# Direct-block one-hot matrices moved into the d1 weight region and built inside the edge loop, with the d1 weight load split in two

A Trainium2 kernel in raw Bass, reviewed for correctness before it was run.

## The reference

~~~python
import numpy as np
import jax
import jax.numpy as jnp
def _softmax(x, axis=-1):
    return jax.nn.softmax(x, axis=axis)
def _gelu(x):
    return jax.nn.gelu(x, approximate=True)
def _silu(x):
    return jax.nn.silu(x)
def _sigmoid(x):
    return jax.nn.sigmoid(x)
def _layernorm(x, axis=-1, eps=1e-05):
    m = jnp.mean(x, axis=axis, keepdims=True)
    v = jnp.var(x, axis=axis, keepdims=True)
    return (x - m) / jnp.sqrt(v + eps)
def _scatter_add(tgt, idx, src, axis=0):
    return tgt.at[idx].add(src)
def _segment_sum(src, seg, n):
    return jax.ops.segment_sum(src, seg, n)
kernel_name = 'mk_gnn_resnorm_d2_gnn_r32_e8f6f0'
def setup_inputs(seed: int=0):
    np.random.seed(seed)
    _w = jnp.asarray
    def _rec_inputs():
        import jax
        import jax.numpy as jnp
        _gk = jax.random.key(seed)
        x = -0.0002928 + 1 * jax.random.normal(jax.random.fold_in(_gk, 1), (512, 256), jnp.float32)
        src = jax.random.randint(jax.random.fold_in(_gk, 2), (16384,), 0, 512, jnp.int32)
        dst = jnp.minimum((512 * jax.random.uniform(jax.random.fold_in(_gk, 3), (16384,)) ** 2.0).astype(jnp.int32), 16383)
        _o = jnp.argsort(dst, stable=True)
        src = src[_o]
        dst = dst[_o]
        edge_attr_512 = -9.86303e-05 + 0.999976 * jax.random.normal(jax.random.fold_in(_gk, 11), (16384, 512), jnp.float32)
        return (x, src, dst, edge_attr_512)
    x, src, dst, edge_attr_512 = _rec_inputs()
    def _L0_gnn_setup():
        import jax, jax.numpy as jnp
        import numpy as np
        N_NODES = 512
        LN_EPS = 1e-05
        SCALE = 30.0
        def _layer_norm(x, g, b):
            mu = jnp.mean(x, axis=-1, keepdims=True)
            var = jnp.mean(jnp.square(x - mu), axis=-1, keepdims=True)
            return (x - mu) * jax.lax.rsqrt(var + LN_EPS) * g + b
        key = jax.random.key(seed)
        ks = jax.random.split(key, 20)
        N, E, H, EIN, D = (512, 16384, 256, 512, 1024)
        def lin(k, fan_in, fan_out):
            k1, k2 = jax.random.split(k)
            lim = 1.0 / np.sqrt(fan_in)
            w = jax.random.uniform(k1, (fan_in, fan_out), jnp.float32, -lim, lim)
            b = jax.random.uniform(k2, (fan_out,), jnp.float32, -lim, lim)
            return (w, b)
        h_V = jax.random.normal(ks[0], (N, H), jnp.float32)
        h_E = jax.random.normal(ks[1], (E, EIN), jnp.float32)
        edge_idx = jax.random.randint(ks[2], (2, E), 0, N, jnp.int64)
        m0_w, m0_b = lin(ks[3], EIN, H)
        m1_w, m1_b = lin(ks[4], H, H)
        m2_w, m2_b = lin(ks[5], H, H)
        d0_w, d0_b = lin(ks[6], H, D)
        d1_w, d1_b = lin(ks[7], D, D)
        d2_w, d2_b = lin(ks[8], D, H)
        ln1_g = jnp.ones((H,), jnp.float32)
        ln1_b = jnp.zeros((H,), jnp.float32)
        ln2_g = jnp.ones((H,), jnp.float32)
        ln2_b = jnp.zeros((H,), jnp.float32)
        return dict(h_V=h_V, h_E=h_E, edge_idx=edge_idx, m0_w=m0_w, m0_b=m0_b, m1_w=m1_w, m1_b=m1_b, m2_w=m2_w, m2_b=m2_b, d0_w=d0_w, d0_b=d0_b, d1_w=d1_w, d1_b=d1_b, d2_w=d2_w, d2_b=d2_b, ln1_g=ln1_g, ln1_b=ln1_b, ln2_g=ln2_g, ln2_b=ln2_b)
    _L0_gnn_all = _L0_gnn_setup()
    _L0_gnn_in = {k: v for k, v in _L0_gnn_all.items() if k in ('m0_w', 'm0_b', 'm1_w', 'm1_b', 'm2_w', 'm2_b', 'd0_w', 'd0_b', 'd1_w', 'd1_b', 'd2_w', 'd2_b', 'ln1_g', 'ln1_b', 'ln2_g', 'ln2_b')}
    del _L0_gnn_all
    def _L1_gnn_setup():
        import jax, jax.numpy as jnp
        import numpy as np
        N_NODES = 3125
        N_EDGES = 9375
        D_MODEL = 256
        N_HEADS = 8
        D_HEAD = D_MODEL // N_HEADS
        def _layernorm(x, w, b, eps=1e-05):
            mu = jnp.mean(x, axis=-1, keepdims=True)
            var = jnp.var(x, axis=-1, keepdims=True)
            return (x - mu) * jax.lax.rsqrt(var + eps) * w + b
        key = jax.random.key(seed)
        ks = jax.random.split(key, 16)
        d, h = (D_MODEL, D_MODEL)
        s = 1.0 / np.sqrt(d)
        inp = {'x': jax.random.normal(ks[0], (N_NODES, d), dtype=jnp.float32), 'edge_index': jax.random.randint(ks[1], (2, N_EDGES), 0, N_NODES, dtype=jnp.int64), 'Wq': jax.random.normal(ks[2], (d, d), dtype=jnp.float32) * s, 'Wk': jax.random.normal(ks[3], (d, d), dtype=jnp.float32) * s, 'Wv': jax.random.normal(ks[4], (d, d), dtype=jnp.float32) * s, 'O_w': jax.random.normal(ks[5], (d, d), dtype=jnp.float32) * s, 'O_b': jnp.zeros((d,), dtype=jnp.float32), 'ln1_w': jnp.ones((d,), dtype=jnp.float32), 'ln1_b': jnp.zeros((d,), dtype=jnp.float32), 'f1_w': jax.random.normal(ks[6], (d, 2 * d), dtype=jnp.float32) * s, 'f1_b': jnp.zeros((2 * d,), dtype=jnp.float32), 'f2_w': jax.random.normal(ks[7], (2 * d, d), dtype=jnp.float32) / np.sqrt(2 * d), 'f2_b': jnp.zeros((d,), dtype=jnp.float32), 'ln2_w': jnp.ones((d,), dtype=jnp.float32), 'ln2_b': jnp.zeros((d,), dtype=jnp.float32), 'gru_w_ih': jax.random.normal(ks[8], (d, 3 * h), dtype=jnp.float32) * s, 'gru_w_hh': jax.random.normal(ks[9], (h, 3 * h), dtype=jnp.float32) * s, 'gru_b_ih': jnp.zeros((3 * h,), dtype=jnp.float32), 'gru_b_hh': jnp.zeros((3 * h,), dtype=jnp.float32)}
        return inp
    _L1_gnn_all = _L1_gnn_setup()
    _L1_gnn_in = {k: v for k, v in _L1_gnn_all.items() if k in ('Wq', 'Wk', 'Wv', 'O_w', 'O_b', 'ln1_w', 'ln1_b', 'f1_w', 'f1_b', 'f2_w', 'f2_b', 'ln2_w', 'ln2_b', 'gru_w_ih', 'gru_w_hh', 'gru_b_ih', 'gru_b_hh')}
    del _L1_gnn_all
    return {'x': x, 'src': src, 'dst': dst, 'edge_attr_512': edge_attr_512, 'L0_gnn_m0_w': _L0_gnn_in['m0_w'], 'L0_gnn_m0_b': _L0_gnn_in['m0_b'], 'L0_gnn_m1_w': _L0_gnn_in['m1_w'], 'L0_gnn_m1_b': _L0_gnn_in['m1_b'], 'L0_gnn_m2_w': _L0_gnn_in['m2_w'], 'L0_gnn_m2_b': _L0_gnn_in['m2_b'], 'L0_gnn_d0_w': _L0_gnn_in['d0_w'], 'L0_gnn_d0_b': _L0_gnn_in['d0_b'], 'L0_gnn_d1_w': _L0_gnn_in['d1_w'], 'L0_gnn_d1_b': _L0_gnn_in['d1_b'], 'L0_gnn_d2_w': _L0_gnn_in['d2_w'], 'L0_gnn_d2_b': _L0_gnn_in['d2_b'], 'L0_gnn_ln1_g': _L0_gnn_in['ln1_g'], 'L0_gnn_ln1_b': _L0_gnn_in['ln1_b'], 'L0_gnn_ln2_g': _L0_gnn_in['ln2_g'], 'L0_gnn_ln2_b': _L0_gnn_in['ln2_b'], 'L1_gnn_Wq': _L1_gnn_in['Wq'], 'L1_gnn_Wk': _L1_gnn_in['Wk'], 'L1_gnn_Wv': _L1_gnn_in['Wv'], 'L1_gnn_O_w': _L1_gnn_in['O_w'], 'L1_gnn_O_b': _L1_gnn_in['O_b'], 'L1_gnn_ln1_w': _L1_gnn_in['ln1_w'], 'L1_gnn_ln1_b': _L1_gnn_in['ln1_b'], 'L1_gnn_f1_w': _L1_gnn_in['f1_w'], 'L1_gnn_f1_b': _L1_gnn_in['f1_b'], 'L1_gnn_f2_w': _L1_gnn_in['f2_w'], 'L1_gnn_f2_b': _L1_gnn_in['f2_b'], 'L1_gnn_ln2_w': _L1_gnn_in['ln2_w'], 'L1_gnn_ln2_b': _L1_gnn_in['ln2_b'], 'L1_gnn_gru_w_ih': _L1_gnn_in['gru_w_ih'], 'L1_gnn_gru_w_hh': _L1_gnn_in['gru_w_hh'], 'L1_gnn_gru_b_ih': _L1_gnn_in['gru_b_ih'], 'L1_gnn_gru_b_hh': _L1_gnn_in['gru_b_hh']}
def reference(x, src, dst, edge_attr_512, L0_gnn_m0_w, L0_gnn_m0_b, L0_gnn_m1_w, L0_gnn_m1_b, L0_gnn_m2_w, L0_gnn_m2_b, L0_gnn_d0_w, L0_gnn_d0_b, L0_gnn_d1_w, L0_gnn_d1_b, L0_gnn_d2_w, L0_gnn_d2_b, L0_gnn_ln1_g, L0_gnn_ln1_b, L0_gnn_ln2_g, L0_gnn_ln2_b, L1_gnn_Wq, L1_gnn_Wk, L1_gnn_Wv, L1_gnn_O_w, L1_gnn_O_b, L1_gnn_ln1_w, L1_gnn_ln1_b, L1_gnn_f1_w, L1_gnn_f1_b, L1_gnn_f2_w, L1_gnn_f2_b, L1_gnn_ln2_w, L1_gnn_ln2_b, L1_gnn_gru_w_ih, L1_gnn_gru_w_hh, L1_gnn_gru_b_ih, L1_gnn_gru_b_hh):
    import jax
    import jax.numpy as jnp
    def _L0_gnn_ref(h_V, h_E, edge_idx, m0_w, m0_b, m1_w, m1_b, m2_w, m2_b, d0_w, d0_b, d1_w, d1_b, d2_w, d2_b, ln1_g, ln1_b, ln2_g, ln2_b):
        import jax, jax.numpy as jnp
        import numpy as np
        N_NODES = 512
        LN_EPS = 1e-05
        SCALE = 30.0
        def _layer_norm(x, g, b):
            mu = jnp.mean(x, axis=-1, keepdims=True)
            var = jnp.mean(jnp.square(x - mu), axis=-1, keepdims=True)
            return (x - mu) * jax.lax.rsqrt(var + LN_EPS) * g + b
        gelu = lambda x: jax.nn.gelu(x, approximate=False)
        src_idx = edge_idx[0]
        m = gelu(h_E @ m0_w + m0_b)
        m = gelu(m @ m1_w + m1_b)
        m = gelu(m @ m2_w + m2_b)
        dh = jax.ops.segment_sum(m, src_idx, num_segments=N_NODES) / SCALE
        h = _layer_norm(h_V + dh, ln1_g, ln1_b)
        d = gelu(h @ d0_w + d0_b)
        d = gelu(d @ d1_w + d1_b)
        d = d @ d2_w + d2_b
        return _layer_norm(h + d, ln2_g, ln2_b)
    def _L1_gnn_ref(x, edge_index, Wq, Wk, Wv, O_w, O_b, ln1_w, ln1_b, f1_w, f1_b, f2_w, f2_b, ln2_w, ln2_b, gru_w_ih, gru_w_hh, gru_b_ih, gru_b_hh):
        import jax, jax.numpy as jnp
        import numpy as np
        N_NODES = 3125
        N_EDGES = 9375
        D_MODEL = 256
        N_HEADS = 8
        D_HEAD = D_MODEL // N_HEADS
        def _layernorm(x, w, b, eps=1e-05):
            mu = jnp.mean(x, axis=-1, keepdims=True)
            var = jnp.var(x, axis=-1, keepdims=True)
            return (x - mu) * jax.lax.rsqrt(var + eps) * w + b
        N = x.shape[0]
        H, D = (N_HEADS, D_HEAD)
        Q = (x @ Wq).reshape(N, H, D)
        K = (x @ Wk).reshape(N, H, D)
        V = (x @ Wv).reshape(N, H, D)
        score = jnp.einsum('nhd,ngd->nhg', Q, K) / np.sqrt(D)
        score = jax.nn.softmax(score, axis=-1)
        x1 = jnp.einsum('nhg,ngd->nhd', score, V).reshape(N, H * D)
        src, dst = (edge_index[0], edge_index[1])
        msg = x1[dst] * x1[src]
        attn_out = jax.ops.segment_sum(msg, dst, num_segments=N)
        h = attn_out @ O_w + O_b
        h = x + h
        h = _layernorm(h, ln1_w, ln1_b)
        ffn = jax.nn.relu(h @ f1_w + f1_b) @ f2_w + f2_b
        h = _layernorm(h + ffn, ln2_w, ln2_b)
        gi = h @ gru_w_ih + gru_b_ih
        gh = h @ gru_w_hh + gru_b_hh
        gi_r, gi_z, gi_n = jnp.split(gi, 3, axis=-1)
        gh_r, gh_z, gh_n = jnp.split(gh, 3, axis=-1)
        r = jax.nn.sigmoid(gi_r + gh_r)
        z = jax.nn.sigmoid(gi_z + gh_z)
        n = jnp.tanh(gi_n + r * gh_n)
        return (1.0 - z) * n + z * h
    edge_index = jnp.stack([src, dst])
    x = _layernorm(x + _L0_gnn_ref(x, edge_attr_512, edge_index, L0_gnn_m0_w, L0_gnn_m0_b, L0_gnn_m1_w, L0_gnn_m1_b, L0_gnn_m2_w, L0_gnn_m2_b, L0_gnn_d0_w, L0_gnn_d0_b, L0_gnn_d1_w, L0_gnn_d1_b, L0_gnn_d2_w, L0_gnn_d2_b, L0_gnn_ln1_g, L0_gnn_ln1_b, L0_gnn_ln2_g, L0_gnn_ln2_b), axis=-1)
    x = _layernorm(x + _L1_gnn_ref(x, edge_index, L1_gnn_Wq, L1_gnn_Wk, L1_gnn_Wv, L1_gnn_O_w, L1_gnn_O_b, L1_gnn_ln1_w, L1_gnn_ln1_b, L1_gnn_f1_w, L1_gnn_f1_b, L1_gnn_f2_w, L1_gnn_f2_b, L1_gnn_ln2_w, L1_gnn_ln2_b, L1_gnn_gru_w_ih, L1_gnn_gru_w_hh, L1_gnn_gru_b_ih, L1_gnn_gru_b_hh), axis=-1)
    return x
_drawn_inputs = setup_inputs
def setup_inputs(seed=0):
    import zlib
    import numpy as np
    out = dict(_drawn_inputs(seed))
    spreads = {'L0_gnn_ln1_g': (1.0, 0.2),
     'L0_gnn_ln1_b': (0.0, 0.1),
     'L0_gnn_ln2_g': (1.0, 0.2),
     'L0_gnn_ln2_b': (0.0, 0.1),
     'L1_gnn_O_b': (0.0, 0.456),
     'L1_gnn_ln1_w': (1.0, 0.2),
     'L1_gnn_ln1_b': (0.0, 0.1),
     'L1_gnn_f1_b': (0.0, 0.1),
     'L1_gnn_f2_b': (0.0, 0.1),
     'L1_gnn_ln2_w': (1.0, 0.2),
     'L1_gnn_ln2_b': (0.0, 0.1),
     'L1_gnn_gru_b_ih': (0.0, 0.1),
     'L1_gnn_gru_b_hh': (0.0, 0.35)}
    factors = {'edge_attr_512': 8.0,
     'L0_gnn_m0_w': 8.0,
     'L0_gnn_m0_b': 64.0,
     'L0_gnn_m1_w': 5.062,
     'L0_gnn_m1_b': 64.0,
     'L0_gnn_m2_w': 4.636,
     'L0_gnn_m2_b': 123.085,
     'L0_gnn_d0_b': 8.0,
     'L0_gnn_d1_b': 8.0,
     'L0_gnn_d2_b': 3.146}
    for name, (base, spread) in spreads.items():
        noise = np.random.default_rng([zlib.crc32(name.encode()), seed]).standard_normal(out[name].shape)
        drawn = base * np.exp(spread * noise) if base else spread * noise
        out[name] = jnp.asarray(drawn.astype(out[name].dtype))
    for name, factor in factors.items():
        out[name] = (out[name] * factor).astype(out[name].dtype)
    return out
~~~

## The kernel before

This version passed the check below.

Parts that the change does not touch are left out, as marked.

~~~python
from contextlib import ExitStack
import concourse.bass as bass
from concourse import mybir
F32 = mybir.dt.float32
F32R = mybir.dt.float32r
BF16 = mybir.dt.bfloat16
FP16 = mybir.dt.float16
I32 = mybir.dt.int32
ALU = mybir.AluOpType
ACT = mybir.ActivationFunctionType
AX_X = mybir.AxisListType.X
P = 128
N = 512
H = 256
E = 16384
EIN = 512
D = 1024
HEADS = 8
DH = H // HEADS
BLK = 512
TB = BLK // P
NBLK = E // BLK
KE = EIN // P
KH = H // P
KD = D // P
NC = N // P
LN_EPS = 1e-5
PACK_BITS = 12
DIRECT = (NBLK - 2, NBLK - 1)
SORT_BLOCKS = (4,) * 6 + (3,) * 2
SORTS = len(SORT_BLOCKS)
SORT_FIRST = tuple(sum(SORT_BLOCKS[:s]) for s in range(SORTS))
COLS_SORT = max(SORT_BLOCKS) * TB
TILES = COLS_SORT + NC - 1
CHUNK = 5
SORT_TILES = tuple(n * TB + NC - 1 for n in SORT_BLOCKS)
CHUNKS = [(s, c, min(CHUNK, SORT_TILES[s] - c * CHUNK)) for s in range(SORTS) for c in range(-(-SORT_TILES[s] // CHUNK))]
NQ = len(CHUNKS)
COUNT_AFTER = (6, 13, 20, 26)
COUNTS = len(COUNT_AFTER) + 1
ROW = H + 3
COLS = {}
_at = 0
for _name, _n in (("m0_b", KH), ("m1_b", KH), ("ln1_g", KH), ("ln1_b", KH), ("d0_b", KD), ("d1_b", KD),
                  ("t_ln1_w", KH), ("t_ln1_b", KH), ("f1_b", 4), ("t_ln2_w", KH), ("t_ln2_b", KH)):
    COLS[_name] = (_at, _n)
    _at += _n
NCOLS = _at
ROWS = {}
_at = 0
for _name, _n in (("ln1_g", H), ("ln1_b", H), ("d2_b", H), ("ln2_g", H), ("ln2_b", H), ("O_b", H),
# ... lines 52 to 55 left out
NROWS = _at
def gnn_kernel(nc, x_rows_d, edges_d, src_d, dst_d, w0_d, w1_d, w2_d, m2b_d, cols_d, rows_d, d0_d, d1_d, d2_d,
               wqk_d, wv_d, wo_d, f1_d, f2_d, wih_d, whh_d, out_d):
    ctx = ExitStack()
    with ctx:
        mem = [ctx]
        def sb(name, shape, dt=F32):
            return mem[0].enter_context(nc.sbuf_tensor(name, shape, dt))
        def sem(name):
            return ctx.enter_context(nc.semaphore(name))
# ... lines 66 to 69 left out
        ident = sb("ident", [P, P])
        place_mem = ExitStack()
        mem[0] = place_mem
        iota_i = sb("iota_i", [P, N], I32)
        src_i = sb("src_i", [P, E // P], I32)
# ... lines 75 to 78 left out
        all_ones = sb("all_ones", [P, P], BF16)
        group_n = sb("group_n", [P, NC, SORTS])
        group_i = sb("group_i", [P, NC, SORTS], I32)
        group_at = sb("group_at", [P, NC, SORTS])
        sort_row = sb("sort_row", [P, SORTS])
        group_row = sb("group_row", [P, NC, SORTS])
        tile_no = sb("tile_no", [P, SORTS, TB, CHUNK])
        tile_past = sb("tile_past", [P, 3, SORTS, TB, CHUNK])
        rank = sb("rank", [P, NC, SORTS, COLS_SORT])
        place_f = sb("place_f", [P, SORTS * COLS_SORT])
        place_mem.close()
        mem[0] = ctx
        d1_w = sb("d1_w", [P, KD, D])
        edge_mem = ExitStack()
        mem[0] = edge_mem
        w_raw = sb("w_raw", [P, (KE + 2 * KH) * H])
        w_hi_mem = ExitStack()
        mem[0] = w_hi_mem
        w_hi = sb("w_hi", [P, (KE + 2 * KH) * H], F32R)
        w_hi_mem.close()
        mem[0] = edge_mem
        w_hi_free = sb("w_hi_free", [P, (KE + 2 * KH) * H], I32)
        w_lo = sb("w_lo", [P, (KE + 2 * KH) * H], F32R)
        m2b = sb("m2b", [P, H])
        x_raw_mem = ExitStack()
        mem[0] = x_raw_mem
        x_raw = sb("x_raw", [P, 2, KE, BLK])
        x_raw_mem.close()
        mem[0] = edge_mem
        x_free = sb("x_free", [P, 2, KE, BLK], F32R)
        x_hi = sb("x_hi", [P, 2, KE, BLK], F32R)
        x_lo = sb("x_lo", [P, 2, KE, BLK], F32R)
        m_out = sb("m_out", [P, KH, BLK])
        m0_hi = sb("m0_hi", [P, KH, BLK], F32R)
# ... lines 113 to 115 left out
        m2_in = sb("m2_in", [P, 2, 2 * H])
        m2 = sb("m2", [P, 2, TB, ROW])
        sorted_raw = sb("sorted_raw", [P, 2, CHUNK, ROW])
        sorted_hi = sb("sorted_hi", [P, 2, CHUNK, H], F32R)
        sorted_lo = sb("sorted_lo", [P, 2, CHUNK, H], F32R)
        src_hot = sb("src_hot", [P, 2, CHUNK, P], F32R)
        pack_hot = sb("pack_hot", [P, 2, CHUNK, 2 * P], F32R)
        iota = sb("iota", [P, N], FP16)
        no_edge = sb("no_edge", [P, ROW])
        edge_id = sb("edge_id", [P, E // P, ROW - H])
        no_weight = sb("no_weight", [P, P], FP16)
        tile_group = sb("tile_group", [P, SORTS, TB, CHUNK], I32)
        place = sb("place", [P, SORTS * COLS_SORT], I32)
        direct_src = sb("direct_src", [P, len(DIRECT) * TB])
        packed, packed_last = (w_raw[:, at:at + 2 * N].bitcast(I32).rearrange("p (r n) -> p r n", r=2) for at in (0, 2 * N))
        def flat(x, par):
            return x[:, par].rearrange("p k e -> p (k e)")
        HALF_X = KE * BLK // 2
        direct_hot = [flat(x_hi, 0), flat(x_free, 1)]
        direct_pack = [flat(x_lo, 0)[:, i * HALF_X:(i + 1) * HALF_X] for i in range(2)]
        direct_hi = [flat(x_free, 0)[:, 0:HALF_X], flat(x_hi, 1)[:, 0:HALF_X]]
        direct_lo = [flat(x_free, 0)[:, HALF_X:], flat(x_hi, 1)[:, HALF_X:]]
        direct_hot = [x.rearrange("p (t n) -> p t n", t=TB) for x in direct_hot]
        direct_pack, direct_hi, direct_lo = ([x.rearrange("p (t n) -> p t n", t=TB) for x in xs]
                                             for xs in (direct_pack, direct_hi, direct_lo))
        part, part_late = w_raw[:, 2 * N:3 * N].bitcast(I32), w_hi_free[:, 0:N]
        edge_mem.close()
        node_mem = ExitStack()
        mem[0] = node_mem
        rows = sb("rows", [P, NROWS])
        res = sb("res", [P, NC, H])
        hat = sb("hat", [P, NC, H])
        stats = sb("stats", [P, NC, 6])
        mean_var = sb("mean_var", [P, NC, 2])
        rstd = sb("rstd", [P, NC])
        var_eps = sb("var_eps", [P, NC])
        minus_half = sb("minus_half", [P, NC])
# ... lines 153 to 157 left out
        bias_sum = sb("bias_sum", [P, 2, H])
        node_mlp_mem = ExitStack()
        mem[0] = node_mlp_mem
        d_T = sb("d_T", [P, 4, N])
        d0_hi = sb("d0_hi", [P, KD, N], F32R)
# ... lines 163 to 204 left out
        ps = ctx.enter_context(nc.psum_tensor("ps", [P, 8, 512], F32))
        SUM, CNT = 4, 6
        group_sum = ps[:, SUM:SUM + 2].rearrange("p b (h f) -> p (b h) f", h=2)
        group_cnt = ps[:, CNT:CNT + 2].rearrange("p b (h n) -> p (b h) n", h=2)
        sorted_d = nc.dram_tensor("sorted_rows", (SORTS * TILES * P, ROW), F32, kind="Internal").ap()
        SCORE_BANK, OUT_BANK = (2, 6, 2), (3, 1, 0)
        D0_BANK = (4, 6, 7, 5)
        GRU_BANKS = (0, 4, 6, 0)
        NODE_HALF = (range(0, NC // 2), range(NC // 2, NC))
        NH = N // 2
        HALF = (slice(0, NH), slice(NH, N))
# ... lines 216 to 218 left out
        def span(name):
            at, size = ROWS[name]
            return at, at + size
        def row(name, lo=0, n=None):
            at, size = ROWS[name]
            return rows[:, at + lo:at + lo + (n or size)]
# ... lines 225 to 229 left out
            return ps[:, 2 + half, k * NH:(k + 1) * NH]
        def row_half(r):
            return r.rearrange("p (a f) -> p a f", a=1).to_broadcast([P, NC // 2, H])
        def bias_row(i):
            return bias_sum[:, i]
        def row_all(name):
            return row(name).rearrange("p (a f) -> p a f", a=1).to_broadcast([P, NC, H])
        x_loaded = [sem("x_loaded0"), sem("x_loaded1")]
        x0_loaded = [sem("x0_loaded0"), sem("x0_loaded1")]
        w_loaded = [sem(f"w_loaded{g}") for g in range(4)]
        m2b_loaded, idx_loaded = sem("m2b_loaded"), sem("idx_loaded")
        cols_loaded, early_loaded, rows_loaded = sem("cols_loaded"), sem("early_loaded"), sem("rows_loaded")
        d2_loaded, second_loaded = sem("d2_loaded"), sem("second_loaded")
        consts = sem("consts")
        ident_zero, ident_ready = sem("ident_zero"), sem("ident_ready")
        w_hi_done, w_split = sem("w_hi_done"), sem("w_split")
        idx_step, group_ready, ranked, placed = sem("idx_step"), sem("group_ready"), sem("ranked"), sem("placed")
        x_hi_done, x_lo_done = sem("x_hi_done"), sem("x_lo_done")
        l0_done, l1_done, l2_done = sem("l0_done"), sem("l1_done"), sem("l2_done")
        gelu0, gelu1, gelu2 = sem("gelu0"), sem("gelu1"), sem("gelu2")
        gelu0_hi, gelu1_hi = sem("gelu0_hi"), sem("gelu1_hi")
        lo0_done, lo1_done = sem("lo0_done"), sem("lo1_done")
        m2_biased, ids_in = sem("m2_biased"), sem("ids_in")
        filled = [sem(f"filled{s}") for s in range(SORTS)]
        scattered = [sem("scattered0"), sem("scattered1")]
        reloaded = [sem("reloaded0"), sem("reloaded1")]
        sorted_hi_done, sorted_ready, sorted_summed = sem("sorted_hi_done"), sem("sorted_ready"), sem("sorted_summed")
        direct_split, direct_hot_done, direct_summed = sem("direct_split"), sem("direct_hot_done"), sem("direct_summed")
        count_out, count_step = sem("count_out"), sem("count_step")
        hat_ready, hat_turned, act_ready = sem("hat_ready"), sem("hat_turned"), sem("act_ready")
# ... lines 260 to 277 left out
        W = [slice(g * KH * H, (g + 1) * KH * H) for g in range(4)]
        K_HALF = (slice(0, KE // 2), slice(KE // 2, KE))
# ... lines 280 to 283 left out
        LAG_PREP, LAG_SUM = 5, 6
        COUNTS_OUT_AT = tuple(q + LAG_SUM + 1 for q in COUNT_AFTER[:-1])
# ... lines 286 to 295 left out
        def _(sp):
            def load_x(b):
                wait(sp, x_lo_done, 2 * (b - 1))
                sp.dma_start(x_raw[:, b % 2].rearrange("p k e -> p (k e)"), edges_d[b]).then_inc(x_loaded[b % 2], 16)
            def fill(s):
                rows_s = sorted_d[s * TILES * P:(s * TILES + SORT_TILES[s]) * P].rearrange("(t p) f -> p t f", p=P)
                all_rows = no_edge[:].rearrange("p (a f) -> p a f", a=1).to_broadcast([P, SORT_TILES[s], ROW])
                sp.dma_start(rows_s, all_rows).then_inc(filled[s], 16)
            def reload(q):
                sort, c, n = CHUNKS[q]
                if c == 0:
                    past = SORT_FIRST[sort] + SORT_BLOCKS[sort]
                    for par in range(2):
                        sp.wait_ge(scattered[par], 64 * ((past + 1 - par) // 2))
                if q >= 2:
                    sp.wait_ge(sorted_ready, q - 1)
                at = (sort * TILES + CHUNK * c) * P
                sp.dma_start(sorted_raw[:, q % 2, 0:n], sorted_d[at:at + n * P].rearrange("(t p) f -> p t f", p=P)
                             ).then_inc(reloaded[q % 2], 16)
            for g, (ws, ks) in enumerate(zip(W[:2], K_HALF)):
                sp.dma_start(w_raw[:, ws], w0_d[:, ws]).then_inc(w_loaded[g], 16)
                sp.dma_start(x_raw[:, 0, ks].rearrange("p k e -> p (k e)"),
                             edges_d[0][:, ks.start * BLK:ks.stop * BLK]).then_inc(x0_loaded[g], 16)
            sp.dma_start(w_raw[:, W[2]], w1_d).then_inc(w_loaded[2], 16)
            sp.dma_start(w_raw[:, W[3]], w2_d).then_inc(w_loaded[3], 16)
            load_x(1)
            load_x(2)
            sp.wait_ge(consts, 1)
            fill(0)
            for b in range(NBLK):
                if b + 3 < NBLK:
                    load_x(b + 3)
                if b % 4 == 1 and b // 4 + 1 < SORTS:
                    fill(b // 4 + 1)
                if b == NBLK - 6:
                    sp.dma_start(x_rows[:].rearrange("p c f -> p (c f)"), x_rows_d).then_inc(early_loaded, 16)
                    sp.dma_start(d0_w[:].rearrange("p a b -> p (a b)"), d0_d).then_inc(early_loaded, 16)
                    sp.wait_ge(placed, 1)
                    sp.dma_start(d1_w[:].rearrange("p a b -> p (a b)"), d1_d).then_inc(early_loaded, 16)
                if b >= LAG_PREP - 1:
                    reload(b - LAG_PREP + 1)
            for q in range(NBLK - LAG_PREP + 1, NQ):
                reload(q)
            sp.wait_ge(direct_summed, len(DIRECT))
            sp.wait_ge(count_step, 1 + 4 * COUNTS)
            sp.dma_start(rows[:], rows_d.to_broadcast([P, NROWS])).then_inc(rows_loaded, 16)
            sp.wait_ge(d0_done, 2 * KD)
            sp.dma_start(d2_w, d2_d.rearrange("p (a b) -> p a b", b=H)).then_inc(d2_loaded, 16)
            sp.wait_ge(d1_done, KD)
            for dst, src in ((wqk, wqk_d), (wv, wv_d), (w_ih, wih_d), (w_hh, whh_d), (wo, wo_d), (f1_w, f1_d), (f2_w, f2_d)):
                sp.dma_start(dst[:].rearrange("p a b -> p (a b)"), src).then_inc(second_loaded, 16)
            for c in range(NC):
                sp.wait_ge(out_ready, c + 1)
                sp.dma_start(out_d[c], hat[:, c]).then_inc(out_stored, 16)
            sp.wait_ge(out_stored, 16 * NC)
        SECOND = 16 * 7
        @block.gpsimd
        def _(pool):
            pool.iota(iota_i[:], [[1, N]], base=0, channel_multiplier=0)
            pool.memset(group_hot[:], 0.0)
            pool.memset(no_edge[:], -1.0).then_inc(consts, 1)
# ... lines 357 to 362 left out
            pool.affine_select(out=ident[:], in_=ident[:], compare_op=ALU.not_equal, fill=1.0, base=0,
                               pattern=[[-1, P]], channel_multiplier=1).then_inc(ident_ready, 1)
            pool.iota(sort_row[:], [[TILES * P, SORTS]], base=0, channel_multiplier=0,
                      allow_small_or_imprecise_dtypes=True)
            pool.iota(tile_no[:], [[0, SORTS], [CHUNK, TB], [1, CHUNK]], base=0, channel_multiplier=0,
                      allow_small_or_imprecise_dtypes=True).then_inc(consts, 1)
            pool.memset(count[:], 0.0).then_inc(count_step, 1)
            for b in range(DIRECT[0]):
                if b >= 2:
                    pool.wait_ge(scattered[b % 2], 64 * (b // 2))
                if b == 0:
                    pool.wait_ge(placed, 1)
                pool.tensor_copy(m2[:, b % 2, :, H:ROW], edge_id[:, b * TB:(b + 1) * TB]).then_inc(ids_in, 1)
                if b in SORT_FIRST:
                    pool.wait_ge(filled[SORT_FIRST.index(b)], 16)
                pool.wait_ge(ids_in, b + 1)
                for t in range(TB):
                    pool.wait_ge(gelu2, 2 * b + t // 2 + 1)
                    at = place_of(b, t)
                    pool.indirect_dma_start(out=sorted_d, out_offset=bass.IndirectOffsetOnAxis(ap=place[:, at:at + 1], axis=0),
                                            in_=m2[:, b % 2, t], in_offset=None).then_inc(scattered[b % 2], 16)
            norms = [0]
            def inverse_std(chunks):
# ... lines 386 to 388 left out
                pool.tensor_tensor(rstd[:, cs], var_eps[:, cs], minus_half[:, cs], ALU.pow).then_inc(rstd_ready, 1)
            pool.wait_ge(direct_summed, len(DIRECT))
            pool.memset(minus_half[:], -0.5).then_inc(halves, 1)
            pool.wait_ge(halves, 1)
# ... lines 393 to 404 left out
        def _(act):
# ... lines 406 to 409 left out
            def round_x(b):
                for h in range(2):
                    if h == 0:
                        act.wait_ge(x_loaded[b % 2], 16 * ((b + 1) // 2))
                        wait(act, l0_done, 2 * (b - 1))
                    nc.scalar.activation(x_hi[:, b % 2, K_HALF[h]], x_raw[:, b % 2, K_HALF[h]],
                                         ACT.Copy).then_inc(x_hi_done, 1)
# ... lines 417 to 425 left out
            def gelu_2(b, h):
# ... lines 427 to 432 left out
                if b in DIRECT:
                    i = DIRECT.index(b)
                    act.wait_ge(x_lo_done, 2 * DIRECT[0] + 2)
                    act.wait_ge(l0_done, 2 * b + 2)
                    last = nc.scalar.activation(direct_hi[i][:, two], rows_in, ACT.Gelu)
                last.then_inc(gelu2, 1)
# ... lines 439 to 454 left out
            for g, ws in enumerate(W):
                act.wait_ge(w_loaded[g], 16)
                nc.scalar.activation(w_hi[:, ws], w_raw[:, ws], ACT.Copy).then_inc(w_hi_done, 1)
                if g < 2:
                    act.wait_ge(x0_loaded[g], 16)
                    nc.scalar.activation(x_hi[:, 0, K_HALF[g]], x_raw[:, 0, K_HALF[g]], ACT.Copy).then_inc(x_hi_done, 1)
            act.wait_ge(cols_loaded, 16)
            round_x(1)
# ... lines 463 to 479 left out
            gelu_1(NBLK - 1, 0)
            gelu_1(NBLK - 1, 1)
            round_sorted(NQ - 3)
            round_sorted(NQ - 2)
            counts_out(COUNTS - 2)
            gelu_2(NBLK - 1, 0)
            round_sorted(NQ - 1)
            gelu_2(NBLK - 1, 1)
            counts_out(COUNTS - 1)
            turned = [0]
            def affine(half, scale, bias):
                turned[0] += 1
                act.wait_ge(hat_turned, turned[0])
                for k in range(KH):
# ... lines 494 to 497 left out
                    else:
                        nc.scalar.activation(out, src, ACT.Copy).then_inc(act_ready, 1)
            def round_d1w(m):
                if m >= 2:
                    act.wait_ge(d1_done, m - 1)
                nc.scalar.activation(d1w_hi[:, m % 2], d1_w[:, :, m * P:(m + 1) * P], ACT.Copy).then_inc(d1w_hi_done, 1)
            def gelu_split_out(i, out, bias, hi):
                if i >= 4:
                    act.wait_ge(gelu_split, i - 3)
                nc.scalar.activation(d_T[:, i % 4, 0:hi.shape[-1]], out, ACT.Gelu, bias=bias)
                nc.scalar.activation(hi, out, ACT.Gelu, bias=bias).then_inc(gelu_out, 1)
            act.wait_ge(early_loaded, 48)
            round_d1w(0)
            round_d1w(1)
            affine(0, "ln1_g", "ln1_b")
            for i in range(2 * KD):
                half, m = divmod(i, KD)
                if i == 2:
                    affine(1, "ln1_g", "ln1_b")
                act.wait_ge(d0_done, i + 1)
                gelu_split_out(i, ps[:, D0_BANK[m % 4], 0:NH], col("d0_b", m), d0_hi[:, m, HALF[half]])
            for m in range(KD):
                act.wait_ge(d1_done, m + 1)
                gelu_split_out(2 * KD + m, ps[:, m % 4], col("d1_b", m), d1_hi[:, m])
                if m + 2 < KD:
                    round_d1w(m + 2)
                if m in (3, 4):
                    act.wait_ge(d2_loaded, 16)
                    ks = slice((m - 3) * 4, (m - 3) * 4 + 4)
                    nc.scalar.activation(d2w_hi[:, ks], d2_w[:, ks], ACT.Copy).then_inc(d2w_hi_done, 1)
            def qkv(c):
                act.wait_ge(qkv_done, c + 1)
# ... lines 530 to 539 left out
            def sums_out(c, at):
                act.wait_ge(prod_summed, at)
                nc.scalar.activation(x1[:, c], ps[:, OUT_BANK[c], 0:H], ACT.Copy).then_inc(x1_out, 1)
            affine(0, None, None)
            nc.scalar.activation(top[:, 0:1], cols[:, 0:1], ACT.Exp, scale=0.0)
            qkv(0)
# ... lines 546 to 583 left out
        def _(dve):
            def rest_x(b, h):
                dve.wait_ge(x_hi_done, 2 * b + h + 1)
                ks = K_HALF[h]
                nc.vector.tensor_tensor(x_lo[:, b % 2, ks], x_raw[:, b % 2, ks], x_hi[:, b % 2, ks].bitcast(F32),
                                        ALU.subtract).then_inc(x_lo_done, 1)
            def rest_w(g):
                dve.wait_ge(w_hi_done, g + 1)
# ... lines 592 to 599 left out
            GROUP, LOCAL, FAR, NEAR = range(4)
# ... lines 601 to 671 left out
            def hot_src(q):
                _, _, n = CHUNKS[q]
                dve.wait_ge(reloaded[q % 2], 16 * (q // 2 + 1))
                wait(dve, sorted_summed, q - 1)
                every = iota[:, 0:P].rearrange("p (a n) -> p a n", a=1).to_broadcast([P, n, P])
                local = sorted_raw[:, q % 2, 0:n, H:H + 1].to_broadcast([P, n, P])
                nc.vector.tensor_tensor(src_hot[:, q % 2, 0:n], every, local, ALU.is_equal)
            def hot_dst(q, t):
                _, _, n = CHUNKS[q]
                if t < n:
                    near, unit = (sorted_raw[:, q % 2, t, H + i:H + i + 1] for i in (1, 2))
                    nc.vector.tensor_scalar(pack_hot[:, q % 2, t], iota[:, 0:2 * P], near, unit, ALU.is_equal, ALU.mult)
            def rest_sorted(q):
                _, _, n = CHUNKS[q]
                dve.wait_ge(sorted_hi_done, q + 1)
                nc.vector.tensor_tensor(sorted_lo[:, q % 2, 0:n], sorted_raw[:, q % 2, 0:n, 0:H],
                                        sorted_hi[:, q % 2, 0:n].bitcast(F32), ALU.subtract).then_inc(sorted_ready, 1)
            def direct_hots(i):
                dve.wait_ge(l0_done, 2 * DIRECT[0] + 2)
                dve.wait_ge(x_lo_done, 2 * NBLK)
                for t in range(TB):
                    at = i * TB + t
                    nc.vector.tensor_scalar(direct_hot[i][:, t], iota[:], direct_src[:, at:at + 1], None, ALU.is_equal)
                    near, unit = (edge_id[:, DIRECT[i] * TB + t, j:j + 1] for j in (1, 2))
                    nc.vector.tensor_scalar(direct_pack[i][:, t], iota[:, 0:2 * P], near, unit, ALU.is_equal,
                                            ALU.mult).then_inc(direct_hot_done, 1)
            def rest_direct(b, h):
                i, two = DIRECT.index(b), slice(2 * h, 2 * h + 2)
                dve.wait_ge(gelu2, 2 * b + h + 1)
                nc.vector.tensor_tensor(direct_lo[i][:, two], m2[:, b % 2, two, 0:H], direct_hi[i][:, two].bitcast(F32),
                                        ALU.subtract).then_inc(direct_split, 1)
            def add_counts(s, r, far):
                dve.wait_ge(count_out, 2 * s + r + 1)
                dve.wait_ge(count_step, 1 + 4 * s + 2 * r + far)
                source = packed if s < COUNTS - 1 else packed_last
                field = part if s < COUNTS - 2 else part_late
                if far:
                    idx(nc.vector.tensor_scalar(field, source[:, r], PACK_BITS, None, ALU.logical_shift_right))
                else:
                    idx(nc.vector.tensor_scalar(field, source[:, r], (1 << PACK_BITS) - 1, None, ALU.bitwise_and))
                idx_wait()
                into = count[:, 2 * r:2 * r + 2, far * H:(far + 1) * H]
# ... lines 714 to 725 left out
            dve.wait_ge(m2b_loaded, 16)
            for b in range(NBLK - 1):
                q = b - LAG_PREP
                if b + 2 < NBLK:
                    rest_x(b + 2, 0)
                    rest_x(b + 2, 1)
# ... lines 732 to 739 left out
                rest_1(b, 1)
                if q >= 0:
                    hot_src(q)
                    hot_dst(q, 1)
                rest_0(b + 1, 0)
                biased(b, 0)
                biased(b, 1)
                if q >= 0:
                    for t in range(2, CHUNK):
                        hot_dst(q, t)
                    rest_sorted(q)
                rest_0(b + 1, 1)
            direct_hots(0)
            def prepare(q):
                hot_src(q)
                for t in range(CHUNK):
                    hot_dst(q, t)
                rest_sorted(q)
            prepare(NQ - 4)
            rest_direct(DIRECT[0], 0)
            rest_direct(DIRECT[0], 1)
            rest_1(NBLK - 1, 0)
            rest_1(NBLK - 1, 1)
            prepare(NQ - 3)
            prepare(NQ - 2)
            biased(NBLK - 1, 0)
            biased(NBLK - 1, 1)
            prepare(NQ - 1)
            rest_direct(DIRECT[1], 0)
            rest_direct(DIRECT[1], 1)
            direct_hots(1)
            steps = [0]
            def step(ins):
                steps[0] += 1
                ins.then_inc(dve_step, 1)
                return steps[0]
            def link(ins):
                dve.wait_ge(dve_step, step(ins))
            def moments(chunks):
                cs = slice(chunks[0], chunks[-1] + 1)
                for c in chunks:
                    ins = nc.vector.bn_aggr(mean_var[:, c], stats[:, c])
                link(ins)
                nc.vector.tensor_scalar(var_eps[:, cs], mean_var[:, cs, 1], LN_EPS, None, ALU.add).then_inc(var_ready, 1)
                norms[0] += 1
                dve.wait_ge(rstd_ready, norms[0])
            norms = [0]
            def normed(src, out, c):
                return nc.vector.tensor_scalar(out[:, c], src[:, c], mean_var[:, c, 0:1], rstd[:, c:c + 1],
                                               ALU.subtract, ALU.mult)
            def sums_and_stats(chunks, done, product, add):
                written = []
# ... lines 792 to 807 left out
            def rows_after(half, weight, bias, add, hat_count):
                dve.wait_ge(hat_ready, hat_count)
                cs = slice(2 * half, 2 * half + 2)
                out = skip if add else h_rows
                link(nc.vector.tensor_tensor(out[:, cs], hat[:, cs], row_half(row(weight)), ALU.mult))
                nc.vector.tensor_tensor(out[:, cs], out[:, cs], row_half(add if add else row(bias)), ALU.add).then_inc(skip_ready, 1)
                skips[0] += 1
            skips = [0]
            def rest_d1w(m):
                dve.wait_ge(d1w_hi_done, m + 1)
                nc.vector.tensor_tensor(d1w_lo[:, m % 2], d1_w[:, :, m * P:(m + 1) * P], d1w_hi[:, m % 2].bitcast(F32),
                                        ALU.subtract).then_inc(d1w_split, 1)
            def rest_gelu(i, n, hi, lo):
                dve.wait_ge(gelu_out, i + 1)
                nc.vector.tensor_tensor(lo, d_T[:, i % 4, 0:n], hi.bitcast(F32), ALU.subtract).then_inc(gelu_split, 1)
            dve.wait_ge(direct_summed, len(DIRECT))
            dve.wait_ge(early_loaded, 48)
            for half in range(2):
                written = [step(nc.vector.scalar_tensor_tensor(res[:, c], sum_rows(c), 1.0 / 30.0, x_rows[:, c], ALU.mult,
                                                               ALU.add)) for c in NODE_HALF[half]]
                for c, at in zip(NODE_HALF[half], written):
                    dve.wait_ge(dve_step, at)
                    last = nc.vector.bn_stats(stats[:, c], res[:, c])
                link(last)
                moments(NODE_HALF[half])
                hats_written(half, lambda c: normed(res, hat, c))
            for i in range(2 * KD):
                half, m = divmod(i, KD)
                rest_gelu(i, NH, d0_hi[:, m, HALF[half]], d0_lo[:, m, HALF[half]])
                if i in (4, 10):
                    rest_d1w(i // 10)
                if i in (5, 7, 11, 13):
                    piece = (5, 7, 11, 13).index(i)
                    add_counts(COUNTS - 2, piece // 2, piece % 2)
            for m in range(KD):
                rest_gelu(2 * KD + m, N, d1_hi[:, m], d1_lo[:, m])
                if m + 2 < KD:
                    rest_d1w(m + 2)
                if m < 2:
                    for far in range(2):
                        add_counts(COUNTS - 1, m, far)
                if m == 5:
                    dve.wait_ge(rows_loaded, 16)
                    dve.wait_ge(bias_sums, 4)
                    for half in range(2):
                        rows_after(half, "ln1_g", None, bias_row(0), hats[0])
                    link(nc.vector.tensor_tensor(skip2[:], x_rows[:], row_all("ln2_b"), ALU.add))
                if m in (3, 4):
# ... lines 856 to 860 left out
            def between_norms(chunks):
                marks = [step(nc.vector.scalar_tensor_tensor(res[:, c], res[:, c], mean_var[:, c, 0:1], row("ln2_g"),
                                                             ALU.subtract, ALU.mult)) for c in chunks]
                for i, c in enumerate(chunks):
                    dve.wait_ge(dve_step, marks[i])
                    marks[i] = step(nc.vector.scalar_tensor_tensor(res[:, c], res[:, c], rstd[:, c:c + 1], skip2[:, c],
                                                                   ALU.mult, ALU.add))
                for i, c in enumerate(chunks):
                    dve.wait_ge(dve_step, marks[i])
# ... lines 870 to 902 left out
            def out_products(c):
# ... lines 904 to 906 left out
                nc.vector.tensor_tensor(prod[c].rearrange("p (g h d) -> p g h d", h=HEADS, g=HEADS), sm, v,
                                        ALU.mult).then_inc(prod_ready, 1)
            dve.wait_ge(second_loaded, SECOND)
            dve.wait_ge(d2_done, NC)
# ... lines 911 to 994 left out
        def _(pe):
# ... lines 996 to 1000 left out
            def layer_0(b, m):
                out = ps[:, (1, bank_x(b - 1))[m]]
                for k in range(KE):
                    if m == 0 and k % 2 == 0:
                        pe.wait_ge(x_lo_done, 2 * b + k // 2 + 1)
                        if b == 0:
                            pe.wait_ge(w_split, k // 2 + 1)
                    ops = passes(w(0, k, m, w_hi), w(0, k, m, w_lo), x_hi[:, b % 2, k], x_lo[:, b % 2, k])
                    for i, (left, right) in enumerate(ops):
                        last = nc.tensor.matmul(out, left, right, start=(k == 0 and i == 0), stop=(k == KE - 1 and i == 2))
                last.then_inc(l0_done, 1)
            def layer_1(b):
                if b:
# ... lines 1014 to 1064 left out
            def sum_sorted(q):
# ... lines 1066 to 1070 left out
                if q == 0 or q - 1 in COUNT_AFTER:
                    if q:
                        pe.wait_ge(count_out, 2 * COUNT_AFTER.index(q - 1) + 2)
                    clear(CNT)
                    clear(CNT + 1)
# ... lines 1076 to 1078 left out
                for t in range(n):
                    g = bass.ds(groups[t], 1)
                    hot = src_hot[:, q % 2, t]
                    nc.tensor.matmul(group_sum[:, g], hot, sorted_hi[:, q % 2, t], start=False, stop=False,
                                     skip_group_check=True)
                    nc.tensor.matmul(group_sum[:, g], hot, sorted_lo[:, q % 2, t], start=False, stop=True,
                                     skip_group_check=True)
                    last = nc.tensor.matmul(group_cnt[:, g], hot, pack_hot[:, q % 2, t], start=False, stop=True,
                                            skip_group_check=True)
                last.then_inc(sorted_summed, 1)
            def sum_direct(b):
                i = DIRECT.index(b)
                for t in range(TB):
                    pe.wait_ge(direct_hot_done, i * TB + t + 1)
                    if t % 2 == 0:
                        pe.wait_ge(direct_split, 2 * i + t // 2 + 1)
                    for g in range(NC):
                        hot = direct_hot[i][:, t, g * P:(g + 1) * P]
                        nc.tensor.matmul(group_sum[:, g], hot, direct_hi[i][:, t], start=False, stop=False, skip_group_check=True)
                        nc.tensor.matmul(group_sum[:, g], hot, direct_lo[i][:, t], start=False, stop=True, skip_group_check=True)
                        last = nc.tensor.matmul(group_cnt[:, g], hot, direct_pack[i][:, t], start=False, stop=True,
                                                skip_group_check=True)
                last.then_inc(direct_summed, 1)
            def keep_warm(products, bank):
                for _ in range(products):
                    nc.tensor.matmul(ps[:, bank, 0:P], ident[:], ident[:], start=True, stop=True)
            rank_edges()
            keep_warm(16, 0)
            layer_0(0, 0)
            layer_0(0, 1)
            for b in range(NBLK - 1):
                layer_1(b)
                layer_0(b + 1, 0)
                layer_2(b)
                layer_0(b + 1, 1)
                if b >= LAG_SUM:
                    sum_sorted(b - LAG_SUM)
            layer_1(NBLK - 1)
            sum_sorted(NQ - 5)
            sum_sorted(NQ - 4)
            sum_direct(DIRECT[0])
            layer_2(NBLK - 1)
            for q in range(NQ - 3, NQ):
                sum_sorted(q)
            sum_direct(DIRECT[1])
            pe.wait_ge(count_out, 2 * COUNTS)
            keep_warm(24, 7)
# ... lines 1126 to 1142 left out
            def to_rows(lhs, chunks, weights, half, done):
                for c in NODE_HALF[half]:
# ... lines 1145 to 1147 left out
                    last.then_inc(done, 1)
            pe.wait_ge(early_loaded, 48)
            turned = [turn_rows(hat, 0), None]
            for i in range(2 * KD):
# ... lines 1152 to 1276 left out
def kernel(**inputs):
# ... lines 1278 to 1307 left out
    aps = [nc.dram_tensor(f"in_{n}_dram", v.shape, mybir.dt.from_np(v.dtype), kind="ExternalInput").ap() for n, v in data]
    out = nc.dram_tensor("out_dram", (NC, P, H), F32, kind="ExternalOutput").ap()
# ... lines 1310 to 1313 left out
~~~

## The change

The one-hot and pack matrices of the two direct blocks no longer wait for the edge buffers to fall free. They get their own space, laid over the last six of the eight row groups of `d1_w`, and VectorE builds one tile of them per trip in blocks 20 to 27, so the tail after the edge loop gets shorter. The first two groups of `d1_w` are still loaded early, and the other six once the direct sums have been taken. The rounding of the first two `d1` slices and the count additions move within the node MLP to suit the later load.

~~~diff
--- before.py
+++ after.py
@@ -35,8 +35,10 @@
 CHUNK = 5
 SORT_TILES = tuple(n * TB + NC - 1 for n in SORT_BLOCKS)
 CHUNKS = [(s, c, min(CHUNK, SORT_TILES[s] - c * CHUNK)) for s in range(SORTS) for c in range(-(-SORT_TILES[s] // CHUNK))]
 NQ = len(CHUNKS)
+D1_FIRST = KD - 6
+HOTS_AT = NBLK - 12
 COUNT_AFTER = (6, 13, 20, 26)
 COUNTS = len(COUNT_AFTER) + 1
 ROW = H + 3
 COLS = {}
@@ -87,8 +89,15 @@
         rank = sb("rank", [P, NC, SORTS, COLS_SORT])
         place_f = sb("place_f", [P, SORTS * COLS_SORT])
         place_mem.close()
         mem[0] = ctx
+        hot_mem = ExitStack()
+        mem[0] = hot_mem
+        d1_w_first = sb("d1_w_first", [P, D1_FIRST, D])
+        direct_hot = sb("direct_hot", [P, len(DIRECT), TB, N], F32R)
+        direct_pack = sb("direct_pack", [P, len(DIRECT), TB, 2 * P], F32R)
+        hot_mem.close()
+        mem[0] = ctx
         d1_w = sb("d1_w", [P, KD, D])
         edge_mem = ExitStack()
         mem[0] = edge_mem
         w_raw = sb("w_raw", [P, (KE + 2 * KH) * H])
@@ -130,15 +139,11 @@
         packed, packed_last = (w_raw[:, at:at + 2 * N].bitcast(I32).rearrange("p (r n) -> p r n", r=2) for at in (0, 2 * N))
         def flat(x, par):
             return x[:, par].rearrange("p k e -> p (k e)")
         HALF_X = KE * BLK // 2
-        direct_hot = [flat(x_hi, 0), flat(x_free, 1)]
-        direct_pack = [flat(x_lo, 0)[:, i * HALF_X:(i + 1) * HALF_X] for i in range(2)]
         direct_hi = [flat(x_free, 0)[:, 0:HALF_X], flat(x_hi, 1)[:, 0:HALF_X]]
         direct_lo = [flat(x_free, 0)[:, HALF_X:], flat(x_hi, 1)[:, HALF_X:]]
-        direct_hot = [x.rearrange("p (t n) -> p t n", t=TB) for x in direct_hot]
-        direct_pack, direct_hi, direct_lo = ([x.rearrange("p (t n) -> p t n", t=TB) for x in xs]
-                                             for xs in (direct_pack, direct_hi, direct_lo))
+        direct_hi, direct_lo = ([x.rearrange("p (t n) -> p t n", t=TB) for x in xs] for xs in (direct_hi, direct_lo))
         part, part_late = w_raw[:, 2 * N:3 * N].bitcast(I32), w_hi_free[:, 0:N]
         edge_mem.close()
         node_mem = ExitStack()
         mem[0] = node_mem
@@ -238,8 +243,9 @@
         x0_loaded = [sem("x0_loaded0"), sem("x0_loaded1")]
         w_loaded = [sem(f"w_loaded{g}") for g in range(4)]
         m2b_loaded, idx_loaded = sem("m2b_loaded"), sem("idx_loaded")
         cols_loaded, early_loaded, rows_loaded = sem("cols_loaded"), sem("early_loaded"), sem("rows_loaded")
+        d1_loaded = sem("d1_loaded")
         d2_loaded, second_loaded = sem("d2_loaded"), sem("second_loaded")
         consts = sem("consts")
         ident_zero, ident_ready = sem("ident_zero"), sem("ident_ready")
         w_hi_done, w_split = sem("w_hi_done"), sem("w_split")
@@ -330,14 +336,15 @@
                 if b == NBLK - 6:
                     sp.dma_start(x_rows[:].rearrange("p c f -> p (c f)"), x_rows_d).then_inc(early_loaded, 16)
                     sp.dma_start(d0_w[:].rearrange("p a b -> p (a b)"), d0_d).then_inc(early_loaded, 16)
                     sp.wait_ge(placed, 1)
-                    sp.dma_start(d1_w[:].rearrange("p a b -> p (a b)"), d1_d).then_inc(early_loaded, 16)
+                    sp.dma_start(d1_w_first[:].rearrange("p a b -> p (a b)"), d1_d[:, 0:D1_FIRST * D]).then_inc(early_loaded, 16)
                 if b >= LAG_PREP - 1:
                     reload(b - LAG_PREP + 1)
             for q in range(NBLK - LAG_PREP + 1, NQ):
                 reload(q)
             sp.wait_ge(direct_summed, len(DIRECT))
+            sp.dma_start(d1_w[:, D1_FIRST:].rearrange("p a b -> p (a b)"), d1_d[:, D1_FIRST * D:]).then_inc(d1_loaded, 16)
             sp.wait_ge(count_step, 1 + 4 * COUNTS)
             sp.dma_start(rows[:], rows_d.to_broadcast([P, NROWS])).then_inc(rows_loaded, 16)
             sp.wait_ge(d0_done, 2 * KD)
             sp.dma_start(d2_w, d2_d.rearrange("p (a b) -> p a b", b=H)).then_inc(d2_loaded, 16)
@@ -506,15 +513,16 @@
                     act.wait_ge(gelu_split, i - 3)
                 nc.scalar.activation(d_T[:, i % 4, 0:hi.shape[-1]], out, ACT.Gelu, bias=bias)
                 nc.scalar.activation(hi, out, ACT.Gelu, bias=bias).then_inc(gelu_out, 1)
             act.wait_ge(early_loaded, 48)
-            round_d1w(0)
-            round_d1w(1)
             affine(0, "ln1_g", "ln1_b")
             for i in range(2 * KD):
                 half, m = divmod(i, KD)
                 if i == 2:
                     affine(1, "ln1_g", "ln1_b")
+                if i in (8, 11):
+                    act.wait_ge(d1_loaded, 16)
+                    round_d1w(i // 11)
                 act.wait_ge(d0_done, i + 1)
                 gelu_split_out(i, ps[:, D0_BANK[m % 4], 0:NH], col("d0_b", m), d0_hi[:, m, HALF[half]])
             for m in range(KD):
                 act.wait_ge(d1_done, m + 1)
@@ -685,17 +693,14 @@
                 _, _, n = CHUNKS[q]
                 dve.wait_ge(sorted_hi_done, q + 1)
                 nc.vector.tensor_tensor(sorted_lo[:, q % 2, 0:n], sorted_raw[:, q % 2, 0:n, 0:H],
                                         sorted_hi[:, q % 2, 0:n].bitcast(F32), ALU.subtract).then_inc(sorted_ready, 1)
-            def direct_hots(i):
-                dve.wait_ge(l0_done, 2 * DIRECT[0] + 2)
-                dve.wait_ge(x_lo_done, 2 * NBLK)
-                for t in range(TB):
-                    at = i * TB + t
-                    nc.vector.tensor_scalar(direct_hot[i][:, t], iota[:], direct_src[:, at:at + 1], None, ALU.is_equal)
-                    near, unit = (edge_id[:, DIRECT[i] * TB + t, j:j + 1] for j in (1, 2))
-                    nc.vector.tensor_scalar(direct_pack[i][:, t], iota[:, 0:2 * P], near, unit, ALU.is_equal,
-                                            ALU.mult).then_inc(direct_hot_done, 1)
+            def direct_hots(i, t):
+                at = i * TB + t
+                nc.vector.tensor_scalar(direct_hot[:, i, t], iota[:], direct_src[:, at:at + 1], None, ALU.is_equal)
+                near, unit = (edge_id[:, DIRECT[i] * TB + t, j:j + 1] for j in (1, 2))
+                nc.vector.tensor_scalar(direct_pack[:, i, t], iota[:, 0:2 * P], near, unit, ALU.is_equal,
+                                        ALU.mult).then_inc(direct_hot_done, 1)
             def rest_direct(b, h):
                 i, two = DIRECT.index(b), slice(2 * h, 2 * h + 2)
                 dve.wait_ge(gelu2, 2 * b + h + 1)
                 nc.vector.tensor_tensor(direct_lo[i][:, two], m2[:, b % 2, two, 0:H], direct_hi[i][:, two].bitcast(F32),
@@ -748,9 +753,10 @@
                     for t in range(2, CHUNK):
                         hot_dst(q, t)
                     rest_sorted(q)
                 rest_0(b + 1, 1)
-            direct_hots(0)
+                if HOTS_AT <= b < HOTS_AT + len(DIRECT) * TB:
+                    direct_hots(*divmod(b - HOTS_AT, TB))
             def prepare(q):
                 hot_src(q)
                 for t in range(CHUNK):
                     hot_dst(q, t)
@@ -766,9 +772,8 @@
             biased(NBLK - 1, 1)
             prepare(NQ - 1)
             rest_direct(DIRECT[1], 0)
             rest_direct(DIRECT[1], 1)
-            direct_hots(1)
             steps = [0]
             def step(ins):
                 steps[0] += 1
                 ins.then_inc(dve_step, 1)
@@ -833,12 +838,12 @@
                 hats_written(half, lambda c: normed(res, hat, c))
             for i in range(2 * KD):
                 half, m = divmod(i, KD)
                 rest_gelu(i, NH, d0_hi[:, m, HALF[half]], d0_lo[:, m, HALF[half]])
-                if i in (4, 10):
-                    rest_d1w(i // 10)
-                if i in (5, 7, 11, 13):
-                    piece = (5, 7, 11, 13).index(i)
+                if i in (10, 12):
+                    rest_d1w(i // 12)
+                if i in (3, 5, 7, 13):
+                    piece = (3, 5, 7, 13).index(i)
                     add_counts(COUNTS - 2, piece // 2, piece % 2)
             for m in range(KD):
                 rest_gelu(2 * KD + m, N, d1_hi[:, m], d1_lo[:, m])
                 if m + 2 < KD:
@@ -1092,12 +1097,12 @@
                     pe.wait_ge(direct_hot_done, i * TB + t + 1)
                     if t % 2 == 0:
                         pe.wait_ge(direct_split, 2 * i + t // 2 + 1)
                     for g in range(NC):
-                        hot = direct_hot[i][:, t, g * P:(g + 1) * P]
+                        hot = direct_hot[:, i, t, g * P:(g + 1) * P]
                         nc.tensor.matmul(group_sum[:, g], hot, direct_hi[i][:, t], start=False, stop=False, skip_group_check=True)
                         nc.tensor.matmul(group_sum[:, g], hot, direct_lo[i][:, t], start=False, stop=True, skip_group_check=True)
-                        last = nc.tensor.matmul(group_cnt[:, g], hot, direct_pack[i][:, t], start=False, stop=True,
+                        last = nc.tensor.matmul(group_cnt[:, g], hot, direct_pack[:, i, t], start=False, stop=True,
                                                 skip_group_check=True)
                 last.then_inc(direct_summed, 1)
             def keep_warm(products, bank):
                 for _ in range(products):
~~~

## The check

The check is the build for the chip, then a run in the instruction-level simulator with its race detector on. The run must end, and the outputs must be finite and agree with the reference within bounds. The ways it can end:

A. it passes
B. a data race: two accesses to the same memory (SBUF, PSUM or DRAM) that nothing orders, a PSUM bank conflict among them
C. a semaphore race: a wait that different increments can meet, or an increment or clear that is not ordered with a wait and can change what the wait sees
D. deadlock or hang: instructions wait on each other for ever, whether the build finds the cycle, the simulator stops, or the run times out
E. NaN or inf turns up in an output or on the way
F. wrong values: finite, but they differ from the reference by more than the check allows
G. a read of memory that was never written or still holds another tile's data, or an access out of bounds
H. the build refuses the kernel: no space, an operand or instruction that the hardware rules do not allow, or a check of the builder such as low-precision accumulation
I. the chip stops the program with an error

## The review, before the run

**Overlay geometry.** `hot_mem` opens where `place_mem` closed, and `d1_w` opens at the same address after `hot_mem.close()`.
- `d1_w_first` is 2·1024·4 = 8 KiB per partition. `direct_hot` is 2·4·512·4 = 16 KiB and `direct_pack` is 2·4·256·4 = 8 KiB.
- The sum is 32 KiB, exactly `d1_w` (8·1024·4). `d1_w[:, D1_FIRST:]` therefore covers the two hot tensors, and `d1_w_first` is `d1_w[:, 0:2]`.
- There is no growth and no spill into `w_raw`. The close-and-reallocate idiom is already used for `w_hi`/`w_hi_free` and `x_raw`/`x_free`.

**Hot writes against the old placement tensors.** This deserves the least trust, because `direct_hots` lost both its waits and now writes over `place_mem`.
- The first write is at b = 20. In that trip VectorE has run `hot_src(15)`, which waits on `reloaded`.
- SP issues a sort's first reload only after waiting on `scattered`. Pool's scatters come after `pool.wait_ge(placed, 1)`.
- So VectorE at b = 20 is ordered after `placed`, the same event on which the old full `d1_w` load relied. No VectorE use of the old placement tensors comes after the instruction that raises `placed`.
- The production of `direct_src` is not shown. It comes from the index work, and nothing suggests it falls later than block 20.

**Hot writes against PE reads.** `HOTS_AT <= b < HOTS_AT + 8` gives b = 20..27, inside `range(31)`. `divmod` walks (0,0)..(1,3), so `direct_hot_done` rises 1..8 in the order that `i * TB + t + 1` expects. The increment sits on the second write of each pair, as before.

**PE reads against the second d1 load.** SP issues it after `sp.wait_ge(direct_summed, len(DIRECT))`, and each direct block's last matmul adds one. The first load touches only the low 8 KiB and still follows `placed`.

**Readers of `d1_w`.**
- ScalarE holds `early_loaded` 48 (still three DMAs) and waits `d1_loaded` 16 before `round_d1w(0)` and `round_d1w(1)`; 8//11 = 0 and 11//11 = 1.
- VectorE reads `d1_w` in `rest_d1w` behind `d1w_hi_done`, which carries ScalarE's waits. 10//12 = 0 and 12//12 = 1.
- The rounding precedes gelu 8 and gelu 11, while VectorE needs it only after `rest_gelu(10)` and `rest_gelu(12)`. No cycle arises.

**Deadlock through SP.** The second load stands before `sp.wait_ge(count_step, 1 + 4 * COUNTS)`. That wait (21) needs the count additions at m = 0 and 1, which need d1 results and so this load. In this order it resolves. `d1_loaded` has one producer and one increment of 16.

**Removed waits and the remaining aliases.** `direct_hi` and `direct_lo` still lie in `x_free` and `x_hi`.
- `gelu_2` waits `x_lo_done` 62 and `l0_done` 2b+2 before writing `direct_hi`.
- `rest_direct` writes `direct_lo` only after `gelu2`, which carries those waits. For block 31 that includes `l0_done` 64, so PE is done with `x_hi[1]`.
- Nothing else leaned on the two dropped VectorE waits.

**Count additions.** Pieces at i = 3, 5, 7, 13 keep the order r, far. `add_counts` waits `count_step` 13..16 in turn, and `count_out` 7 and 8 come from `counts_out(COUNTS - 2)`, before the node stage. `part_late` and `rows` keep their ordering, since `rows` loads after all 21 steps.

**Later writes to `d1w_hi` and `d1w_lo`.** They move later only, into tensors already live through d0, so no new overlap appears.

**Shapes and dtypes.**
- `direct_hot[:, i, t]` is [128, 512] against `iota[:]`, and `direct_pack[:, i, t]` is [128, 256] against `iota[:, 0:2 * P]`.
- Both outputs are F32R, as the earlier views were, and the PE operands slice the free dimension only.
- `d1_d[:, 0:D1_FIRST * D]` and its complement cover all 8192 columns.

**Numerics.** The same values and products are summed in the same PE order.

Chances: A 93%, B 3%, C 0.5%, D 1%, E 0.5%, F 0.7%, G 0.6%, H 0.6%, I 0.1%.

Forecast: A.

## The result

The version read memory that it had not written, or went out of bounds.

~~~text
RuntimeError: Attempt to read data for sbuf tensor d1_w (id: 30) accessed memory that's potentially conflicting with
  - d1_w_first (line 65, 
~~~

## The repair

A later version passed the same check. Against the failing version:

~~~diff
--- before.py
+++ after.py
@@ -86,19 +86,19 @@
         group_row = sb("group_row", [P, NC, SORTS])
         tile_no = sb("tile_no", [P, SORTS, TB, CHUNK])
         tile_past = sb("tile_past", [P, 3, SORTS, TB, CHUNK])
         rank = sb("rank", [P, NC, SORTS, COLS_SORT])
         place_f = sb("place_f", [P, SORTS * COLS_SORT])
         place_mem.close()
         mem[0] = ctx
         hot_mem = ExitStack()
         mem[0] = hot_mem
-        d1_w_first = sb("d1_w_first", [P, D1_FIRST, D])
+        sb("d1_w_first", [P, D1_FIRST, D])
         direct_hot = sb("direct_hot", [P, len(DIRECT), TB, N], F32R)
         direct_pack = sb("direct_pack", [P, len(DIRECT), TB, 2 * P], F32R)
         hot_mem.close()
         mem[0] = ctx
         d1_w = sb("d1_w", [P, KD, D])
         edge_mem = ExitStack()
         mem[0] = edge_mem
         w_raw = sb("w_raw", [P, (KE + 2 * KH) * H])
         w_hi_mem = ExitStack()
@@ -331,19 +331,19 @@
             for b in range(NBLK):
                 if b + 3 < NBLK:
                     load_x(b + 3)
                 if b % 4 == 1 and b // 4 + 1 < SORTS:
                     fill(b // 4 + 1)
                 if b == NBLK - 6:
                     sp.dma_start(x_rows[:].rearrange("p c f -> p (c f)"), x_rows_d).then_inc(early_loaded, 16)
                     sp.dma_start(d0_w[:].rearrange("p a b -> p (a b)"), d0_d).then_inc(early_loaded, 16)
                     sp.wait_ge(placed, 1)
-                    sp.dma_start(d1_w_first[:].rearrange("p a b -> p (a b)"), d1_d[:, 0:D1_FIRST * D]).then_inc(early_loaded, 16)
+                    sp.dma_start(d1_w[:, 0:D1_FIRST].rearrange("p a b -> p (a b)"), d1_d[:, 0:D1_FIRST * D]).then_inc(early_loaded, 16)
                 if b >= LAG_PREP - 1:
                     reload(b - LAG_PREP + 1)
             for q in range(NBLK - LAG_PREP + 1, NQ):
                 reload(q)
             sp.wait_ge(direct_summed, len(DIRECT))
             sp.dma_start(d1_w[:, D1_FIRST:].rearrange("p a b -> p (a b)"), d1_d[:, D1_FIRST * D:]).then_inc(d1_loaded, 16)
             sp.wait_ge(count_step, 1 + 4 * COUNTS)
             sp.dma_start(rows[:], rows_d.to_broadcast([P, NROWS])).then_inc(rows_loaded, 16)
             sp.wait_ge(d0_done, 2 * KD)
~~~

## Which parts matter

Each of these was run through the same check:

- only the part of the repair at lines 340 to 340 (from `sp.dma_start(d1_w_first[:].rearrange("p a b -> p (a b)"), d1_d[:, 0:D1`) of the failing version: passed the check

## Why

**The cause.** The change loads the first two row groups of the d1 weights through one tensor handle and reads them through another. The load, line 340 of the failing version, is `sp.dma_start(d1_w_first[:].rearrange("p a b -> p (a b)"), d1_d[:, 0:D1_FIRST * D])`. The readers use `d1_w`: `round_d1w` takes `d1_w[:, :, m * P:(m + 1) * P]`, and `rest_d1w` takes the same slice. The middle `:` spans all eight groups, so it includes groups 0 and 1.

**The arithmetic.** `D1_FIRST = KD - 6` is 2, so `d1_w_first` holds 2·1024·4 bytes, 8 KiB per partition. `direct_hot` takes 16 KiB and `direct_pack` 8 KiB. Together they make 32 KiB, the size of `d1_w`. `hot_mem.close()` comes just before `d1_w` is allocated, so `d1_w` lies over all three, with its groups 0 and 1 over `d1_w_first`.

The six upper groups are rewritten through the new handle by `d1_w[:, D1_FIRST:]`, the load counted on `d1_loaded`. The two lower groups are never written through `d1_w`. In the simulator their bytes still belong to `d1_w_first`, although they hold the right weights.

**The order of events.**
- SP issues the load into `d1_w_first` in the trip with `b == NBLK - 6`.
- After `direct_summed`, SP loads the other six groups through `d1_w`.
- ScalarE waits for `early_loaded` 48. At i = 8 of its d0 loop it also waits for `d1_loaded` 16, then calls `round_d1w(0)`, since 8 // 11 is 0.
- Among the printed lines this is the first read of `d1_w`. VectorE's `rest_d1w(0)` must wait for `d1w_hi_done`.

The simulator refuses the read with "Attempt to read data for sbuf tensor d1_w (id: 30) accessed memory that's potentially conflicting with", naming `d1_w_first`. By line count, line 65 in the message is the `return` inside the helper `sb`, so it tells where the tensor was allocated, not where it was written or read.

**Why the version before passed.** It wrote all of `d1_w` in one DMA through `d1_w` itself. The older overlays in the printed lines behave alike. `part_late`, a view of `w_hi_free`, is written by `add_counts` before it is used. The direct views of `x_free` are written by `gelu_2`, `rest_direct` and, in that version, `direct_hots` before the PE reads them.

**The repair.** The line that matters is the load, whose destination becomes `d1_w[:, 0:D1_FIRST]`. With that line alone, the version passed. All eight groups are then written through the handle that reads them.

The other hunk only drops the Python name `d1_w_first`. The call `sb("d1_w_first", ...)` must stay: it is the 8 KiB pad that keeps `direct_hot` and `direct_pack` clear of groups 0 and 1, and the repaired version keeps it.

**Cure or silence.** By the arithmetic, both forms of the load write the same bytes at the same point in SP's stream and raise the same semaphore. The repair therefore moves no data and changes no order. It gives the bytes their right owner, which removes the objection and nothing else. The passing run fits this layout: had the pad not covered groups 0 and 1, the early load would have hit one-hot data still in use.

**Not settled.** The message is cut off, so the instruction that made the read, and whether further tensors were listed, cannot be seen. Whether the failing version's output would have matched with the ownership check off was not run.

## On a chip

Probably no harm: by the layout arithmetic both handles name the same addresses, and ScalarE and VectorE wait for all three early loads before they read. The Trainium skill's SBUF page describes an operand as a start address with steps and counts, so which tensor name wrote the bytes plays no part in a read. No run on a chip is shown.

## The review in hindsight

The review worked out the very overlap that fails, "`d1_w_first` is `d1_w[:, 0:2]`", and closed it with "The close-and-reallocate idiom is already used for `w_hi`/`w_hi_free` and `x_raw`/`x_free`." That took the precedent as covering this use. In the printed uses of those pairs, bytes are written through the later handle before being read through it. Here two groups are written through the earlier handle and read through the later one.

The step "Readers of `d1_w`" then checked waits and slice numbers, not the handle of the write; those waits are unchanged in the version that passed. Setting the destination `d1_w_first[:]` beside the source `d1_w[:, :, m * P:(m + 1) * P]` would have shown that nothing writes `d1_w[:, 0:2]` by that name, which is case G, given 0.6%.

The least trust went to the `place_mem` overlay, where the argument through `placed` was sound. The 32 KiB count, the deadlock trace through SP and the block 20 to 27 count were also right.

## What to carry to other kernels

When tensors share memory by closing one allocation and opening another, list for each read the handle it uses, and check that every byte of the slice was last written through that same handle. For reads like those of ScalarE and VectorE here, equal addresses and correct semaphores do not satisfy the simulator, which refuses bytes that still belong to the earlier tensor. When a single load is split in two, check both destinations against the full slice that the readers take; an earlier tensor may stay as a pad while the load names the later one, but check that the loaded slice stays inside that pad for as long as the other earlier tensors are in use.
